# A change to a kernel

A Trainium2 kernel in Tile. Each change is traced through the code before it is run; then its result is given, and at the end why.

## The inputs

The reference program's inputs, by name, type and shape:

~~~text
L0_attn_x: float32 [2, 2048, 256]
L0_attn_means: float32 [8, 256]
L0_attn_prompt_weight: float32 [16, 256]
L0_attn_x_proj_weight: float32 [64, 256]
L0_attn_dt_projs_weight: float32 [256, 32]
L0_attn_dt_projs_bias: float32 [256]
L0_attn_A_logs: float32 [256, 16]
L0_attn_Ds: float32 [256]
L0_ffn_w_gate: float32 [256, 8]
L0_ffn_w1: float32 [8, 256, 512]
L0_ffn_w3: float32 [8, 256, 512]
L0_ffn_w2: float32 [8, 512, 256]
~~~

## The kernel

This version passes the check below. Parts that the changes do not touch are left out, as marked.

~~~python
from contextlib import ExitStack
import concourse.bass as bass
import concourse.tile as tile
from concourse import mybir
from concourse._compat import with_exitstack
from concourse.ap import dram_disjoint_views
from concourse.masks import make_identity, make_upper_triangular
F32 = mybir.dt.float32
BF16 = mybir.dt.bfloat16
I32 = mybir.dt.int32
AF = mybir.ActivationFunctionType
ALU = mybir.AluOpType
AX = mybir.AxisListType
PSUM = bass.MemoryType.PSUM
DRAM = bass.MemoryType.DRAM
P = 128
CH = 512
LN_EPS = 1e-5
NORM_EPS_SQ = 1e-24
LOWEST = -3.0e38
LOG1P = (
    (1.0093577, 1.1060627), (-0.08225194, 3.2574694), (-1.424736, 2.702104), (-2.321687, 0.43240654),
# ... lines 23 to 25 left out
def scan_moe_kernel(
# ... lines 27 to 31 left out
    x_proj_wT: bass.AP,
    dt_wT: bass.AP,
    dt_bias: bass.AP,
    a_logs: bass.AP,
# ... lines 36 to 39 left out
):
    nc = tc.nc
    B, L, D = x.shape
    E = w_up.shape[0]
    K = choosers.shape[2] - E
    NS = prompt_wT.shape[1]
    R = dt_wT.shape[0]
    H = w_down.shape[2] * P // D
    J = L // P
    ND = D // P
    NH = H // P
    NCH = L // CH
    JC = CH // P
    XP = R + 2 * NS
    TS = P
    NT = (2 * B * L - E) // TS + E
    SH = 4
    BJ = B * J
    assert K == E == 8 and R == 32 and L % CH == 0 and H == CH
    NQ = 4
    Q = NS // NQ
    G = P // Q
    assert Q * G == P and G == 32
    cst = ctx.enter_context(tc.tile_pool(name="cst", bufs=1))
    lst = ctx.enter_context(tc.tile_pool(name="lst", bufs=4))
    pre = ctx.enter_context(tc.tile_pool(name="pre", bufs=4))
    prep = ctx.enter_context(tc.tile_pool(name="prep", bufs=2))
    scn = ctx.enter_context(tc.tile_pool(name="scn", bufs=2))
    ffn = ctx.enter_context(tc.tile_pool(name="ffn", bufs=2))
    ps_s = ctx.enter_context(tc.tile_pool(name="ps_s", bufs=1, space=PSUM))
    ps_t = ctx.enter_context(tc.tile_pool(name="ps_t", bufs=2, space=PSUM))
    ps_h = ctx.enter_context(tc.tile_pool(name="ps_h", bufs=1, space=PSUM))
    ps_m = ctx.enter_context(tc.tile_pool(name="ps_m", bufs=2, space=PSUM))
    front = ctx.enter_context(ExitStack())
    tok = front.enter_context(tc.tile_pool(name="tok", bufs=8))
    sml = front.enter_context(tc.tile_pool(name="sml", bufs=1))
    dram = ctx.enter_context(tc.tile_pool(name="dram", bufs=1, space=DRAM))
    w_row = cst.tile([P, NT], I32, name="w_row")
    line_of = [cst.tile([P, J], I32, name=f"line_of{b}") for b in range(B)]
    token_of = cst.tile([P, NT], I32, name="token_of")
    first = [cst.tile([K, NCH], F32, name=f"first{b}") for b in range(B)]
    last = [cst.tile([K, NCH], F32, name=f"last{b}") for b in range(B)]
    ROWS = B * L + TS
    xn_d = dram.tile([ROWS, D + SH], F32, name="xn")
    acc_d = dram.tile([ROWS, D], F32, name="acc")
    bc_d = [
        [dram.tile([2 * NS, CH], F32, name=f"bc{b}_{c}") for c in range(NCH)] for b in range(B)
# ... lines 87 to 89 left out
    KE = K + E
    chosen_by = cst.tile([P, ND, KE], F32, name="chosen_by")
    nc.sync.dma_start(chosen_by, choosers)
    assert KE <= G
    x_rows = [x[b].rearrange("(p j) d -> p j d", j=J) for b in range(B)]
    def load_x(b: int, j0: int, pool=tok):
        xt = pool.tile([P, JC, D + SH], F32, tag="tok", name="xt")
        nc.sync.dma_start(xt[:, :, 0:D], x_rows[b][:, j0 : j0 + JC, :])
        return xt
    xts = [load_x(b, j0) for b in range(B) for j0 in range(0, J, JC)]
    ident = cst.tile([P, P], F32, name="ident")
    make_identity(nc, ident)
    for xt in xts:
        nc.gpsimd.memset(xt[:, :, D:], 0.0)
    before = cst.tile([P, P], F32, name="before")
    make_upper_triangular(nc, before, val=1.0, diag=False)
    ones = cst.tile([P, P], F32, name="ones")
    nc.vector.memset(ones, 1.0)
    mask = cst.tile([P, G], F32, name="mask")
    nc.vector.tensor_reduce(mask, ident.rearrange("p (t n) -> p t n", n=Q), AX.X, ALU.add)
    idx_l = sml.tile([P, BJ, K], F32, name="idx_l")
    nc.gpsimd.iota(
        idx_l, pattern=[[0, BJ], [1, K]], base=-K, channel_multiplier=0,
        allow_small_or_imprecise_dtypes=True,
    )
    BK = B * K
    idx_m = sml.tile([P, BK, J], F32, name="idx_m")
    nc.gpsimd.iota(
        idx_m.rearrange("p (b k) j -> p b k j", b=B), pattern=[[0, B], [1, K], [0, J]], base=-K,
        channel_multiplier=0, allow_small_or_imprecise_dtypes=True,
    )
    keep = sml.tile([P, BK, J], F32, name="keep")
    nc.vector.memset(keep, 1.0)
    nc.vector.memset(keep[:, :, 0:1], 0.0)
    keep2 = sml.tile([P, E, BJ], F32, name="keep2")
    nc.vector.memset(keep2, 1.0)
    nc.vector.memset(keep2[:, :, 0:1], 0.0)
    idx_t = cst.tile([P, NT], F32, name="idx_t")
    nc.gpsimd.iota(
        idx_t, pattern=[[1, NT]], base=0, channel_multiplier=0,
        allow_small_or_imprecise_dtypes=True,
    )
    LC = 8
    idx_p = cst.tile([P, P, LC], BF16, name="idx_p")
    nc.gpsimd.iota(
        idx_p, pattern=[[1, P], [0, LC]], base=0, channel_multiplier=0,
        allow_small_or_imprecise_dtypes=True,
    )
    part_p = cst.tile([P, B], F32, name="part_p")
    nc.gpsimd.iota(
        part_p, pattern=[[P, B]], base=0, channel_multiplier=1, allow_small_or_imprecise_dtypes=True
    )
    part_j = cst.tile([P, J], BF16, name="part_j")
    nc.gpsimd.iota(
        part_j, pattern=[[1, J]], base=1, channel_multiplier=0, allow_small_or_imprecise_dtypes=True
    )
    spare = cst.tile([P, 1], F32, name="spare")
    nc.gpsimd.iota(
        spare, pattern=[[0, 1]], base=B * L + 1, channel_multiplier=1,
        allow_small_or_imprecise_dtypes=True,
    )
    log1p_a = cst.tile([P, len(LOG1P)], F32, name="log1p_a")
    for i, (a, _) in enumerate(LOG1P):
        nc.vector.memset(log1p_a[:, i : i + 1], a)
    zero = cst.tile([P, D + SH], F32, name="zero")
    nc.vector.memset(zero, 0.0)
    te8 = cst.tile([P, NT], F32, name="te8")
    row_p = cst.tile([P, 1], F32, name="row_p")
    nc.gpsimd.iota(
        row_p, pattern=[[0, 1]], base=0, channel_multiplier=1, allow_small_or_imprecise_dtypes=True
    )
    NW = 3
    w13_sb = [cst.tile([P, 2 * ND * H], F32, name=f"w13_{i}") for i in range(NW - 1)]
    w2_sb = [cst.tile([P, NH * D], F32, name=f"w2_{i}") for i in range(NW - 1)]
    at = cst.tile([K, CH], F32, name="at")
    nc.gpsimd.iota(
        at, pattern=[[1, CH]], base=0, channel_multiplier=0, allow_small_or_imprecise_dtypes=True
    )
    begins = cst.tile([K, NCH], F32, name="begins")
    nc.gpsimd.iota(
        begins, pattern=[[-CH, NCH]], base=0, channel_multiplier=0,
        allow_small_or_imprecise_dtypes=True,
    )
    pwT = cst.tile([P, ND, NS], F32, name="pwT")
    nc.sync.dma_start(pwT, prompt_wT.rearrange("(h p) s -> p h s", p=P))
    xpT = cst.tile([P, ND, XP], F32, name="xpT")
    nc.sync.dma_start(xpT, x_proj_wT.rearrange("(h p) c -> p h c", p=P))
    dtT = cst.tile([R, D], F32, name="dtT")
    nc.sync.dma_start(dtT, dt_wT)
    bias = cst.tile([P, ND], F32, name="bias")
    nc.sync.dma_start(bias, dt_bias)
    dcol = cst.tile([P, ND], F32, name="dcol")
    nc.sync.dma_start(dcol, ds_)
    na = cst.tile([P, ND, NS], F32, name="na")
    nc.sync.dma_start(na, a_logs)
    nc.sync.dma_start(xn_d[B * L :, :], zero)
    nc.sync.dma_start(acc_d[B * L :, :], zero[:, 0:D])
    def rsqrt(r, v, shape):
        guess = sml.tile(shape, I32, tag="rs_g", name="rs_g")
        nc.vector.tensor_scalar(guess, v[:].bitcast(I32), 1, None, ALU.logical_shift_right)
        nc.vector.tensor_scalar(
            r[:].bitcast(I32), guess, -1.0, float(0x5F3759DF), ALU.mult, ALU.add
        )
        t = sml.tile(shape, F32, tag="rs_t", name="rs_t")
        for _ in range(3):
            nc.vector.scalar_tensor_tensor(t, v, -0.5, r, ALU.mult, ALU.mult)
            nc.vector.tensor_mul(t, t, r)
            nc.vector.scalar_tensor_tensor(r, t, 1.5, r, ALU.add, ALU.mult)
    sq = sml.tile([P, ND, K], F32, tag="sq_m", name="sq_m")
    nc.vector.tensor_mul(sq, chosen_by[:, :, 0:K], chosen_by[:, :, 0:K])
    pk = ps_m.tile([P, KE + K], F32, tag="m", name="pk")
    for h in range(ND):
        nc.tensor.matmul(pk[:, 0:KE], lhsT=ones, rhs=chosen_by[:, h, :], start=h == 0, stop=h == ND - 1)
    for h in range(ND):
        nc.tensor.matmul(pk[:, KE:], lhsT=ones, rhs=sq[:, h, :], start=h == 0, stop=h == ND - 1)
    chooser = cst.tile([P, ND, G], F32, name="chooser")
    nc.vector.memset(chooser, 0.0)
    nc.vector.scalar_tensor_tensor(
        chooser[:, :, 0:KE], pk[:, 0:KE].unsqueeze(1).to_broadcast([P, ND, KE]), -1.0 / D, chosen_by, ALU.mult,
        ALU.add,
    )
    m_len = sml.tile([P, K], F32, tag="m_len", name="m_len")
    nc.vector.tensor_scalar_max(m_len, pk[:, KE:], NORM_EPS_SQ)
    m_scale = sml.tile([P, K], F32, tag="m_scale", name="m_scale")
    rsqrt(m_scale, m_len, [P, K])
    def small_weights():
        diag = cst.tile([P, ND, P], F32, name="diag")
        for h in range(ND):
            nc.vector.tensor_scalar(diag[:, h, :], ident, dcol[:, h : h + 1], None, ALU.mult)
        cp = cst.tile([K, XP], F32, name="cp")
        nc.vector.memset(cp, 0.0)
        pc = ps_m.tile([K, NS], F32, tag="m", name="pc")
        for h in range(ND):
            nc.tensor.matmul(
                pc, lhsT=chosen_by[:, h, 0:K], rhs=pwT[:, h, :], start=h == 0, stop=h == ND - 1
            )
        nc.vector.tensor_copy(cp[:, R + NS :], pc)
        nc.scalar.activation(na, na, AF.Exp)
        nc.vector.tensor_scalar_mul(na, na, -1.0)
        return diag, cp
    def over(v, last_dim):
        return v.unsqueeze(2).to_broadcast([P, v.shape[1], last_dim])
    def first_of_max(v, m, i):
        n = v.shape[1]
        nc.vector.tensor_reduce(m, v, AX.X, ALU.max)
        c = sml.tile([P, n, K], F32, tag="fm_c", name="fm_c", bufs=2)
        nc.vector.tensor_tensor(c, v, over(m, K), ALU.is_equal)
        nc.vector.tensor_mul(c, c, idx_l[:, 0:n, :])
        nc.vector.tensor_reduce(i, c, AX.X, ALU.min)
    def list_tokens(place, of_batch, width: int, tag: str, factors, between=()):
        n = place.shape[1]
        lo_hi = []
        for what, op, by in (("lo", ALU.bitwise_and, P - 1), ("hi", ALU.logical_shift_right, 7)):
            v = lst.tile([P, n], I32, tag=f"{tag}i", name="v", bufs=1)
            nc.vector.tensor_scalar(v, place, by, None, op)
            f = lst.tile([P, n], BF16, tag=f"{tag}{what}", name="f", bufs=1)
            nc.vector.tensor_copy(f, v)
            lo_hi.append(f)
        lo, hi = lo_hi
        pl = ps_m.tile([P, 2, width], F32, tag="m", name="pl")
        for m in range(n // LC):
            own = slice(m * LC, (m + 1) * LC)
            one, num = factors(width)
            nc.vector.tensor_tensor(
                one, idx_p, lo[:, own].unsqueeze(1).to_broadcast([P, P, LC]), ALU.is_equal
            )
            nc.vector.tensor_tensor(
                num[:, 2], idx_p[:, 0:width, :], hi[:, own].unsqueeze(1).to_broadcast([P, width, LC]),
                ALU.is_equal,
            )
            b = of_batch[m]
            j0 = m * LC % J
            nc.scalar.activation(num[:, 0], num[:, 2], AF.Copy, scale=part_p[:, b : b + 1])
            nc.vector.tensor_mul(
                num[:, 1], num[:, 2],
                part_j[:, j0 : j0 + LC].unsqueeze(1).to_broadcast([P, width, LC]),
            )
            for i in range(LC):
                nc.tensor.matmul(
                    pl, lhsT=one[:, :, i], rhs=num[:, 0:2, :, i],
                    start=m == 0 and i == 0, stop=m == n // LC - 1 and i == LC - 1,
# ... lines 271 to 273 left out
        by_p = lst.tile([P, width], F32, tag=f"{tag}h", name="by_p", bufs=1)
        nc.vector.tensor_scalar_mul(by_p, pl[:, 0, :], float(J))
        tokens = lst.tile([P, width], F32, tag=f"{tag}t", name="tokens", bufs=1)
        nc.vector.tensor_add(tokens, by_p, pl[:, 1, :])
        return tokens
    def front_factors(width: int):
        one = tok.tile([P, P, LC], BF16, tag="tok", name="one")
        num = tok.tile([P, 3, width, LC], BF16, tag="tok", name="num")
        return one, num
    def late_factors(width: int):
        one = lst.tile([P, P, LC], BF16, tag="one", name="one", bufs=1)
        num = lst.tile([P, 3, width, LC], BF16, tag="num", name="num", bufs=1)
        return one, num
    by_chooser = [ps_h.tile([P, CH], F32, tag=f"h{b}", name="by_chooser") for b in range(B)]
    scores = [ps_s.tile([P, JC, JC, G], F32, tag=f"y{b}", name="scores") for b in range(B)]
    st = sml.tile([P, BJ, 6], F32, tag="st", name="st")
    xTs = {}
    def take_stats(k: int):
        for i in range(JC):
            nc.vector.bn_stats(st[:, k * JC + i, :], xts[k][:, i, 0:D])
    def turn_rows(k: int):
        xTs[k] = prep.tile([P, ND, CH], F32, tag="du" if k % 2 else "dl", name="xT")
        for h in range(ND):
            pool, tag = ((ps_m, "m"), (ps_t, "t"))[h]
            pt = pool.tile([P, JC, P], F32, tag=tag, name="pt_x")
            for i in range(JC):
                nc.tensor.transpose(pt[:, i, :], xts[k][:, i, h * P : (h + 1) * P], ident)
            nc.scalar.copy(xTs[k][:, h, :], pt.rearrange("p i t -> p (i t)"))
    def score(ks):
        for h in range(ND):
            for k in ks:
                b, r0 = k * JC // J, k % (J // JC) * G
                nc.tensor.matmul(
                    by_chooser[b][r0 : r0 + G, :], lhsT=chooser[:, h, :], rhs=xTs[k][:, h, :],
                    start=h == 0, stop=h == ND - 1,
                )
    def turn_scores(b: int):
        scT = scn.tile([P, CH], F32, tag="ht", name="scT", bufs=4)
        nc.scalar.copy(scT, by_chooser[b])
        for i in range(JC):
            nc.tensor.transpose(scores[b][:, :, i, :], scT[:, i * P : (i + 1) * P], ident)
    def of_batch(b: int):
        return scores[b].rearrange("p a i c -> p (a i) c")
    def find_norm():
        nm = sml.tile([P, BJ], F32, tag="nm", name="nm")
        nc.vector.tensor_add(nm, st[:, :, 1], st[:, :, 4])
        nc.vector.tensor_scalar_mul(nm, nm, -0.5)
        df = sml.tile([P, BJ], F32, tag="df", name="df")
        nc.vector.tensor_sub(df, st[:, :, 1], st[:, :, 4])
        nc.vector.tensor_mul(df, df, df)
        ve = sml.tile([P, BJ], F32, tag="ve", name="ve")
# ... lines 325 to 327 left out
        rstd = sml.tile([P, BJ], F32, tag="rstd", name="rstd")
        rsqrt(rstd, ve, [P, BJ])
        nr = sml.tile([P, BJ], F32, tag="nr", name="nr")
# ... lines 331 to 349 left out
    def sort_tokens():
        sc = sml.tile([P, BJ, K], F32, tag="sc", name="sc")
        for b in range(B):
            nc.vector.tensor_tensor(
                sc[:, b * J : (b + 1) * J, :], of_batch(b)[:, :, 0:K],
                m_scale.unsqueeze(1).to_broadcast([P, J, K]), ALU.mult,
            )
        bm = sml.tile([P, BJ], F32, tag="bm", name="bm")
        bk = sml.tile([P, BJ], F32, tag="bk", name="bk")
        first_of_max(sc, bm, bk)
        oh = sml.tile([P, BK, J], F32, tag="both", name="oh")
        nc.vector.tensor_tensor(
            oh.rearrange("p (b k) j -> p b k j", b=B), idx_m.rearrange("p (b k) j -> p b k j", b=B),
            bk.rearrange("p (b j) -> p b j", b=B).unsqueeze(2).to_broadcast([P, B, K, J]),
            ALU.is_equal,
        )
        cum = sml.tile([P, BK, J], F32, tag="cum2", name="cum")
        nc.vector.tensor_tensor_scan(
            cum.rearrange("p k j -> p (k j)"), keep.rearrange("p k j -> p (k j)"),
            oh.rearrange("p k j -> p (k j)"), 0.0, ALU.mult, ALU.add,
        )
        tot = sml.tile([P, BK], F32, tag="tot", name="tot")
        nc.vector.tensor_copy(tot, cum[:, :, J - 1])
        pn = ps_m.tile([P, 2 * BK + B], F32, tag="m", name="pn")
        nc.tensor.matmul(pn[:, 0:BK], lhsT=before, rhs=tot, start=True, stop=True)
        nc.tensor.matmul(pn[:, BK : 2 * BK], lhsT=ones, rhs=tot, start=True, stop=True)
        for b in range(B):
            nc.tensor.matmul(
                pn[0:K, 2 * BK + b : 2 * BK + b + 1], lhsT=tot[:, b * K : (b + 1) * K],
                rhs=ones[:, 0:1], start=True, stop=True,
            )
        cnt = sml.tile([P, BK], F32, tag="cnt", name="cnt")
        nc.vector.tensor_copy(cnt, pn[:, BK : 2 * BK])
        base = sml.tile([P, BK], F32, tag="base", name="base")
        for b in range(B):
            own = slice(b * K, (b + 1) * K)
            nc.vector.tensor_tensor_scan(
                base[:, own], ones[:, 0:K], cnt[:, own], 0.0, ALU.mult, ALU.add
            )
        nc.vector.tensor_sub(base, base, cnt)
        nc.vector.scalar_tensor_tensor(base, base, -1.0, pn[:, 0:BK], ALU.add, ALU.add)
        cntT = sml.tile([K, B], F32, tag="cntT", name="cntT")
        nc.vector.tensor_copy(cntT, pn[0:K, 2 * BK : 2 * BK + B])
        po = ps_m.tile([K, B], F32, tag="m", name="po")
        nc.tensor.matmul(po, lhsT=before[0:K, 0:K], rhs=cntT, start=True, stop=True)
        fst = sml.tile([K, B], F32, tag="fst", name="fst")
        nc.vector.tensor_copy(fst, po)
        nc.vector.tensor_tensor(cum, cum, over(base, J), ALU.add)
        nc.vector.tensor_mul(cum, cum, oh)
        posf = sml.tile([P, BJ], F32, tag="posf", name="posf")
        nc.vector.tensor_reduce(
            posf.rearrange("p (b j) -> p b j", b=B),
            cum.rearrange("p (b k) j -> p b j k", b=B), AX.X, ALU.add,
        )
        pos = cst.tile([P, BJ], I32, name="pos")
        nc.vector.tensor_copy(pos, posf)
        for b in range(B):
            nc.vector.tensor_scalar(first[b], begins, fst[:, b : b + 1], None, ALU.add)
            nc.vector.tensor_scalar(last[b], first[b], cntT[:, b : b + 1], None, ALU.add)
        return pos
    def list_rows(b: int, pos):
        own = slice(b * J, (b + 1) * J)
        tokens = list_tokens(
            pos[:, own], [b] * (J // LC), J, "s", late_factors
        )
        nc.vector.tensor_scalar(line_of[b], tokens, -1.0, None, ALU.add)
    lg = sml.tile([P, BJ, E], F32, tag="lg", name="lg")
    oh_e = sml.tile([P, 2, BJ, E], F32, tag="oh", name="oh_e")
    best = [sml.tile([P, BJ], F32, tag=f"best{i}", name="best") for i in range(2)]
    which = [sml.tile([P, BJ], F32, tag=f"which{i}", name="which") for i in range(2)]
    both = sml.tile([P, E, BJ], F32, tag="both", name="both")
    def choose(b: int):
        own = slice(b * J, (b + 1) * J)
# ... lines 423 to 437 left out
    def route():
# ... lines 439 to 441 left out
        cum = sml.tile([P, E, BJ], F32, tag="cum2", name="cum2")
# ... lines 443 to 446 left out
        tot = sml.tile([P, E], F32, tag="tot2", name="tot2")
        nc.vector.tensor_copy(tot, cum[:, :, BJ - 1])
        pn = ps_m.tile([P, 2 * E], F32, tag="m", name="pn2")
# ... lines 450 to 452 left out
        n_i = sml.tile([P, E], I32, tag="n_i", name="n_i")
        nc.vector.tensor_scalar(n_i, pn[:, E:], float(TS - 1), None, ALU.add)
        nc.vector.tensor_scalar(
            n_i, n_i, TS.bit_length() - 1, None, ALU.logical_shift_right
        )
        nt = sml.tile([P, E], F32, tag="nt", name="nt")
        nc.vector.tensor_copy(nt, n_i)
        end = sml.tile([P, E], F32, tag="end", name="end")
        nc.vector.tensor_tensor_scan(end, ones[:, 0:E], nt, 0.0, ALU.mult, ALU.add)
        base = sml.tile([P, E], F32, tag="base2", name="base2")
        nc.vector.tensor_sub(base, end, nt)
        nc.vector.tensor_scalar(base, base, float(TS), -1.0, ALU.mult, ALU.add)
        nc.vector.tensor_add(base, base, pn[:, 0:E])
        nc.vector.tensor_tensor(cum, cum, over(base, BJ), ALU.add)
        at = sml.tile([P, 2, BJ, E], F32, tag="at", name="at_slot")
        for i in range(2):
            nc.vector.tensor_mul(at[:, i], oh[:, i], cum.rearrange("p e j -> p j e"))
        sf = sml.tile([P, 2, BJ], F32, tag="sf", name="sf")
        nc.vector.tensor_reduce(sf, at, AX.X, ALU.add)
        slot = sml.tile([P, 2 * BJ], I32, tag="slot", name="slot")
        nc.vector.tensor_copy(slot, sf.rearrange("p i j -> p (i j)"))
        def find_weights():
            ge = sml.tile([P, NT, E], F32, tag="ge", name="ge")
# ... lines 476 to 478 left out
            te = sml.tile([P, NT], F32, tag="te", name="te")
            nc.vector.tensor_reduce(te, ge, AX.X, ALU.add)
            nc.vector.tensor_scalar_min(te, te, float(E - 1))
            nc.vector.tensor_scalar(te8, te, -float(E), None, ALU.add)
            held = sml.tile([P, NT], F32, tag="held", name="held")
            nc.vector.memset(held[:, 0:NW], 0.0)
            nc.vector.tensor_tensor(held[:, NW:], te[:, NW:], te[:, : NT - NW], ALU.is_equal)
            nc.vector.tensor_scalar(held, held, float(E * P), row_p, ALU.mult, ALU.add)
            nc.vector.scalar_tensor_tensor(w_row, te, float(P), held, ALU.mult, ALU.add)
            for t in tiles[: NW - 1]:
                t.load_up()
                t.load_down()
        def find_shares():
            share = sml.tile([P, BJ, SH], F32, tag="share", name="share")
# ... lines 493 to 501 left out
            for b in range(B):
                nc.sync.dma_start(
                    xn_d[b * L : (b + 1) * L, D:].rearrange("(p j) c -> p j c", j=J),
                    share[:, b * J : (b + 1) * J, :],
                )
        tokens = list_tokens(
            slot, [m * LC // J % B for m in range(2 * BJ // LC)], NT, "e", front_factors,
            [lambda: None, find_weights, lambda: None, find_shares],
        )
        none = sml.tile([P, NT], F32, tag="none", name="none")
        nc.vector.tensor_scalar(none, tokens, 0.0, spare, ALU.is_equal, ALU.mult)
        nc.vector.scalar_tensor_tensor(token_of, tokens, -1.0, none, ALU.add, ALU.add)
    def gather_scan(b: int, c: int):
        xs = pre.tile([P, JC, D + SH], F32, tag="tok", name="xs")
        for i in range(JC):
            q = c * JC + i
            nc.gpsimd.indirect_dma_start(
                out=xs[:, i, :], out_offset=None, in_=xn_d,
                in_offset=bass.IndirectOffsetOnAxis(ap=line_of[b][:, q : q + 1], axis=0),
            )
        return xs
    class Piece:
        def __init__(self, b: int, c: int):
            self.b, self.c = b, c
            self.zs, self.ys, self.bts = [None] * NQ, [None] * ND, [None] * NQ
        def gather(self):
            self.xs = gather_scan(self.b, self.c)
        def turn(self, h: int):
            if h == 0:
                self.u = pre.tile([P, ND, CH], F32, tag="tok", name="u")
            pt = ps_m.tile([P, JC, P], F32, tag="m", name="pt_u")
            for i in range(JC):
                nc.tensor.transpose(pt[:, i, :], self.xs[:, i, h * P : (h + 1) * P], ident)
            nc.scalar.copy(self.u[:, h, :], pt.rearrange("p i t -> p (i t)"))
        def find_members(self):
            b, c = self.b, self.c
            self.member = scn.tile([K, CH], F32, tag="member", name="member", bufs=1)
            nc.vector.tensor_scalar(self.member, at, first[b][:, c : c + 1], None, ALU.is_ge)
            nc.vector.scalar_tensor_tensor(
                self.member, at, last[b][:, c : c + 1], self.member, ALU.is_lt, ALU.mult
            )
        def project(self, h: int):
            if h == 0:
                self.px = ps_m.tile([XP, CH], F32, tag="m", name="px")
            nc.tensor.matmul(
                self.px, lhsT=xpT[:, h, :], rhs=self.u[:, h, :], start=h == 0, stop=False
            )
        def end_projection(self):
            nc.tensor.matmul(self.px, lhsT=cp, rhs=self.member, start=False, stop=True)
            self.xd = prep.tile([XP, CH], F32, tag="xd", name="xd")
            nc.scalar.copy(self.xd, self.px)
            nc.sync.dma_start(bc_d[self.b][self.c], self.xd[R:XP, :])
        def load_z(self, q: int):
            z = scn.tile([P, CH // G, G], F32, tag=f"z{q}", name="z", bufs=1)
            rows = bc_d[self.b][self.c][NS + q * Q : NS + (q + 1) * Q, :]
            nc.sync.dma_start(
                z.rearrange("p a t -> p (a t)"),
                rows.unsqueeze(0).to_broadcast([G, Q, CH]),
            )
            self.zs[q] = z
        def mask_z(self, q: int):
            z = self.zs[q]
            nc.vector.tensor_mul(z, z, mask.unsqueeze(1).to_broadcast([P, CH // G, G]))
        def load_b(self, q: int):
            bt = scn.tile([P, Q, CH], F32, tag="b", name="bt")
            nc.sync.dma_start(
                bt, bc_d[self.b][self.c][q * Q : (q + 1) * Q, :].partition_broadcast(P)
            )
            self.bts[q] = bt
        def step_size(self, h: int):
            if h == 0:
                self.e = pre.tile([P, ND, CH], F32, tag="tok", name="e")
                self.r = pre.tile([P, ND, CH], F32, tag="tok", name="r")
                self.sq = {}
            pd = ps_m.tile([P, CH], F32, tag="m", name="pd")
            nc.tensor.matmul(
                pd, lhsT=dtT[:, h * P : (h + 1) * P], rhs=self.xd[0:R, :], start=True, stop=True
            )
            nc.scalar.activation(self.e[:, h, :], pd, AF.Abs, bias=bias[:, h : h + 1])
            nc.scalar.activation(self.r[:, h, :], pd, AF.Relu, bias=bias[:, h : h + 1])
            nc.scalar.activation(self.e[:, h, :], self.e[:, h, :], AF.Exp, scale=-1.0)
        def square(self, h: int, i: int):
            self.sq[h, i] = scn.tile([P, CH], F32, tag="sq", name="sq", bufs=3)
            nc.scalar.activation(
                self.sq[h, i], self.e[:, h, :], AF.Square, bias=log1p_a[:, i : i + 1]
            )
        def series(self, h: int, i: int):
            if h == 0 and i == 0:
                self.dl = prep.tile([P, ND, CH], F32, tag="dl", name="dl")
                self.du = prep.tile([P, ND, CH], F32, tag="du", name="du")
            dl = self.dl[:, h, :]
            if i < len(LOG1P):
                nc.vector.scalar_tensor_tensor(
                    dl, self.sq.pop((h, i)), LOG1P[i][1], dl if i else self.e[:, h, :],
                    ALU.add, ALU.mult,
                )
            elif i == len(LOG1P):
                nc.vector.scalar_tensor_tensor(
                    dl, dl, LOG1P_C, self.r[:, h, :], ALU.mult, ALU.add
                )
            else:
                nc.vector.tensor_mul(self.du[:, h, :], dl, self.u[:, h, :])
        def begin(self, h: int):
            y = ps_s.tile([P, JC, P], F32, tag=f"y{h}", name=f"y{h}")
            for i in range(JC):
                nc.tensor.matmul(
                    y[:, i, :], lhsT=self.u[:, h, i * P : (i + 1) * P], rhs=diag[:, h, :],
                    start=i == 0, stop=False, skip_group_check=True,
                )
            self.ys[h] = y
        def take_sums(self, h: int):
            if h == 0:
                self.yt = late.tile([P, JC, D], F32, tag="yt", name="yt", bufs=2)
            nc.scalar.copy(self.yt[:, :, h * P : (h + 1) * P], self.ys[h])
        def add_sums(self, to):
            add_rows(
                to,
                [
                    (line_of[self.b][:, self.c * JC + i : self.c * JC + i + 1], self.yt[:, i, :])
                    for i in range(JC)
                ],
            )
    carry = cst.tile([P, NQ, ND, Q], F32, name="carry")
    class Step:
        def __init__(self, piece: Piece, q: int, h: int):
            self.piece, self.q, self.h = piece, q, h
            self.da, self.bu, self.ht = [None] * Q, [None] * Q, [None] * JC
        def decay(self, i: int):
            n = self.q * Q + i
            self.da[i] = scn.tile([P, CH], F32, tag="da", name="da", bufs=6)
            nc.scalar.activation(
                self.da[i], self.piece.dl[:, self.h, :], AF.Exp, scale=na[:, self.h, n : n + 1]
            )
        def feed(self, i: int):
            self.bu[i] = scn.tile([P, CH], F32, tag="bu", name="bu", bufs=3)
            nc.vector.tensor_mul(
                self.bu[i], self.piece.du[:, self.h, :], self.piece.bts[self.q][:, i, :]
            )
        def scan(self, i: int):
            p, q, h = self.piece, self.q, self.h
            if i == 0:
                self.hs = late.tile([P, CH, Q], F32, tag="hs", name="hs", bufs=3)
            start = carry[:, q, h, i : i + 1] if p.c else 0.0
            nc.vector.tensor_tensor_scan(
                self.hs[:, :, i], self.da[i], self.bu[i], start, ALU.mult, ALU.add
            )
        def keep_last(self):
            if self.piece.c < NCH - 1:
                nc.scalar.copy(carry[:, self.q, self.h, :], self.hs[:, CH - 1, :])
        def turn(self, i: int):
            pt = ps_t.tile([P, P // G, P], F32, tag="t", name="pt_s")
            for j in range(P // G):
                t0 = i * P + j * G
                nc.tensor.transpose(
                    pt[:, j, :], self.hs[:, t0 : t0 + G, :].rearrange("p t n -> p (t n)"), ident
                )
            self.ht[i] = scn.tile([P, P // G, P], F32, tag="ht", name="ht", bufs=4)
            nc.scalar.copy(self.ht[i], pt)
        def contract(self, i: int):
            p, q = self.piece, self.q
            for j in range(P // G):
                nc.tensor.matmul(
                    p.ys[self.h][j * G : (j + 1) * G, i, :],
                    lhsT=p.zs[q][:, i * (P // G) + j, :], rhs=self.ht[i][:, j, :],
                    start=False, stop=q == NQ - 1, skip_group_check=True,
                )
    out_rows = out.rearrange("b l d -> (b l) d")
    after = mybir.DependencyInfo(mybir.DependencyClass.Sync, mybir.DependencyReason.DATA)
    behind = mybir.DependencyInfo(mybir.DependencyClass.NoSync, mybir.DependencyReason.DATA)
    adding = []
    def wait_for_adds(ins):
        for other in adding:
            tc.add_manual_dep(ins, other.name, after, reason="rows added")
    def add_rows(to, parts):
        now = []
        for numbers, rows in parts:
            ins = nc.gpsimd.indirect_dma_start(
                out=to, out_offset=bass.IndirectOffsetOnAxis(ap=numbers, axis=0),
                in_=rows, in_offset=None, compute_op=ALU.add,
            ).ins
            for other in now:
                tc.declare_no_dep(ins, other, reason="different rows")
            wait_for_adds(ins)
            now.append(ins)
        adding[:] = now
    up_rows = w_up.rearrange("e p c -> (e p) c")
    down_rows = w_down.rearrange("e p c -> (e p) c")
    class Tile:
        def __init__(self, t: int):
            self.t = t
        def fetch(self, to, rows):
            nc.gpsimd.indirect_dma_start(
                out=to[self.t % NW], out_offset=None, in_=rows,
                in_offset=bass.IndirectOffsetOnAxis(ap=w_row[:, self.t : self.t + 1], axis=0),
                bounds_check=E * P - 1, oob_is_err=False,
            )
        def load_up(self):
            self.fetch(w13_sb, up_rows)
        def load_down(self):
            self.fetch(w2_sb, down_rows)
        def load_rows(self):
            self.xg = ffn.tile([P, D + SH], F32, tag="xg", name="xg_sb", bufs=4)
            nc.gpsimd.indirect_dma_start(
                out=self.xg, out_offset=None, in_=xn_d,
                in_offset=bass.IndirectOffsetOnAxis(ap=token_of[:, self.t : self.t + 1], axis=0),
            )
        def turn(self):
            xg = self.xg
            pt = ps_m.tile([P, ND, P], F32, tag="m", name="pt_g")
            for h in range(ND):
                nc.tensor.transpose(pt[:, h, :], xg[:, h * P : (h + 1) * P], ident)
            self.xT = ffn.tile([P, ND, TS], F32, tag="xT", name="xT")
            nc.scalar.copy(self.xT, pt)
            self.own = ffn.tile([P, 1], F32, tag="own", name="own", bufs=6)
            nc.vector.scalar_tensor_tensor(
                self.own, xg[:, D : D + 1], te8[:, self.t : self.t + 1], xg[:, D + 2 : D + 3],
                ALU.is_equal, ALU.mult,
            )
            nc.vector.tensor_add(self.own, self.own, xg[:, D + 1 : D + 2])
        def up(self, i: int):
            wk = w13_sb[self.t % NW][:, i * ND * H : (i + 1) * ND * H].rearrange(
                "p (h f) -> p h f", h=ND
            )
            p = ps_h.tile([P, NH, TS], F32, tag=f"h{i}", name=f"p{i}_ps")
            for f in range(NH):
                for h in range(ND):
                    nc.tensor.matmul(
                        p[:, f, :], lhsT=wk[:, h, f * P : (f + 1) * P], rhs=self.xT[:, h, :],
                        start=h == 0, stop=h == ND - 1,
                    )
            if i == 0:
                self.p1 = p
                self.s = ffn.tile([P, NH, TS], F32, tag="t", name="t_sb")
                nc.scalar.activation(self.s, p, AF.Tanh, scale=0.5)
            else:
                self.p3 = p
        def silu(self):
            nc.vector.scalar_tensor_tensor(self.s, self.s, 1.0, self.p1, ALU.add, ALU.mult)
        def gate(self):
            self.g = ffn.tile([P, NH, TS], F32, tag="g", name="g")
            nc.vector.scalar_tensor_tensor(self.g, self.s, 0.5, self.p3, ALU.mult, ALU.mult)
        def down(self):
            w2 = w2_sb[self.t % NW].rearrange("p (f d) -> p f d", f=NH)
            py = ps_m.tile([P, D], F32, tag="m", name="py")
            for f in range(NH):
                nc.tensor.matmul(
                    py, lhsT=self.g[:, f, :], rhs=w2[:, f, :], start=f == 0, stop=f == NH - 1
                )
            yo = ffn.tile([P, D], F32, tag="yo", name="yo", bufs=3)
            nc.scalar.activation(yo, py, AF.Copy, scale=self.own)
            add_rows(acc_d, [(token_of[:, self.t : self.t + 1], yo)])
    pieces = [Piece(b, c) for b in range(B) for c in range(NCH)]
    tiles = [Tile(t) for t in range(NT)]
    n_x = len(xts)
    acc_rows = [(acc_d[r : r + CH, :], x.rearrange("b l d -> (b l) d")[r : r + CH, :]) for r in range(0, B * L, CH)]
    def begin_sums(k: int):
        nc.sync.dma_start(*acc_rows[k])
    for k in range(n_x):
        take_stats(k)
# ... lines 761 to 770 left out
    for k in range(n_x - 1):
        normalize(k, True)
    for b in range(B):
        choose(b)
# ... lines 775 to 777 left out
    for t in tiles[:NW]:
        t.load_rows()
    pos = sort_tokens()
    diag, cp = small_weights()
    front.close()
    late = ctx.enter_context(tc.tile_pool(name="late", bufs=1))
    w13_sb.append(late.tile([P, 2 * ND * H], F32, name=f"w13_{NW - 1}"))
    w2_sb.append(late.tile([P, NH * D], F32, name=f"w2_{NW - 1}"))
    tiles[NW - 1].load_up()
    tiles[NW - 1].load_down()
    NSUB = Q
    steps = [Step(p, q, h) for p in pieces for q in range(NQ) for h in range(ND)]
    SP_ = NQ * ND
    later = {}
    now = 0
    def vector_work(t: int):
        for when in sorted(later):
            later[when] = [(u, do) for u, do in later[when] if u > t or do()]
    def part_up(t: int, i: int):
        def do():
            vector_work(t - 1)
            tiles[t].up(i)
            later.setdefault(now + 2, []).append((t, tiles[t].silu if i == 0 else tiles[t].gate))
            if i == 1 and t + NW < NT:
                tiles[t + NW].load_up()
        return do
    def part_down(t: int):
        def do():
            if t + 2 < NT:
                turn_tile(t + 2)
            vector_work(t)
            tiles[t].down()
            if t + NW < NT:
                tiles[t + NW].load_down()
        return do
    def turn_tile(t: int):
        tiles[t].turn()
        if t + NW < NT:
            tiles[t + NW].load_rows()
# ... lines 817 to 825 left out
    def first_series(h: int):
        for i in range(len(LOG1P) + 2):
            if i < len(LOG1P):
                p.square(h, i)
            p.series(h, i)
    lead = [
        [lambda: list_rows(0, pos)], [p.gather], [], [], [], [lambda: p.turn(0)],
        [lambda: p.turn(1), p.find_members],
        [lambda: p.project(0), lambda: p.project(1), p.end_projection],
        [lambda: p.load_b(0), *(lambda q=q: p.load_z(q) for q in range(NQ)), lambda: p.step_size(0)],
        [lambda: p.step_size(1), lambda: first_series(0)], [lambda: first_series(1)],
        [lambda: p.begin(0), lambda: p.begin(1)], [lambda: p.mask_z(0)],
    ]
    ahead = len(lead)
    for n, more in enumerate(lead):
# ... lines 841 to 844 left out
        for _, do in later.pop(now, []):
# ... lines 846 to 853 left out
    on_pe, on_dve = [0.0] * n_all, [0.0] * n_all
    def at_place(step: int, place: int, do, pe: float = 0.0, dve: float = 0.0):
        step, place = step + place // NSUB, place % NSUB
        plan.setdefault((step, place), []).append(do)
        on_pe[step * NSUB + place] += pe
        on_dve[step * NSUB + place] += dve
    for n, p in enumerate(pieces):
        s0 = n * SP_
        for q in range(1, NQ):
            at_place(max(s0 + 2 * q - 3, 0), NSUB - 1 if n or q > 1 else 0, lambda p=p, q=q: p.load_b(q))
        if n:
            s1 = s0 - SP_
            at_place(max(s1 - 1, 0), 1 if n > 1 else 0, p.gather)
            for h in range(ND):
                at_place(s1 + 1, 2 + h, lambda p=p, h=h: p.turn(h), 0.5)
                at_place(s1 + 2, 1 + 2 * h, lambda p=p, h=h: p.project(h), 0.95)
                at_place(s1 + 3 + h, 2 - 2 * h, lambda p=p, h=h: p.step_size(h), 1.0)
                for i, place in enumerate(((17, 18, 20, 21, 23, 25), (19, 22, 24, 26, 28, 30))[h]):
                    if i < len(LOG1P):
                        at_place(s1, place - 2, lambda p=p, h=h, i=i: p.square(h, i))
                    at_place(s1, place, lambda p=p, h=h, i=i: p.series(h, i), 0.0, 0.6)
            at_place(s1 + 2, 0, p.find_members, 0.0, 1.2)
            at_place(s1 + 3, 0, p.end_projection, 0.95)
            for q, load, use in ((0, 16, 22), (1, 20, 27), (2, 29, 33), (3, 37, 41)):
                at_place(s1, load, lambda p=p, q=q: p.load_z(q))
                at_place(s1, use, lambda p=p, q=q: p.mask_z(q), 0.0, 0.6)
            at_place(s1 + 5, NSUB - 1, lambda p=p: p.load_b(0))
            at_place(s0, 3, lambda p=p: p.begin(0), 0.9)
            at_place(s0 + 1, 1, lambda p=p: p.begin(1), 0.9)
        s2 = s0 + SP_
        to = acc_d if n + 1 < len(pieces) else out_rows
        at_place(s2, 0, lambda p=p: p.take_sums(0))
        at_place(s2, 3, lambda p=p: p.take_sums(1))
        at_place(s2 + (n + 1 < len(pieces)), 0 if n + 1 < len(pieces) else 3, lambda p=p, to=to: p.add_sums(to))
    at_place(2, 3, lambda: list_rows(1, pos), 2.5, 4.0)
    for q in range(1, NQ):
        at_place(2 * q - 1, 2, lambda q=q: pieces[0].mask_z(q), 0.0, 0.6)
    for n in range(NSUB * len(steps)):
        on_dve[n] += 1.75
        if n >= NSUB:
            on_pe[n] += (0.0, 0.9, 0.9, 1.1)[n % NSUB]
    PART, PART_DVE = 2.05, 0.5
    left = len(jobs) - ahead
    ratio = (sum(on_pe[:n_places]) + left * PART) / (sum(on_dve[:n_places]) + left * PART_DVE)
    pe_now = dve_now = 0.0
    copied = False
    for k in range(len(steps) + 1):
        step = steps[k] if k < len(steps) else None
        before_ = steps[k - 1] if k else None
        for i in range(NSUB):
            if step:
# ... lines 905 to 911 left out
            if before_:
                if i == 0:
                    before_.keep_last()
                elif i < 3:
                    before_.turn(2 * i - 2)
                    before_.turn(2 * i - 1)
                else:
                    for n in range(JC):
                        before_.contract(n)
# ... lines 921 to 935 left out
            if given == len(jobs) and not copied:
                copied = True
                for r0 in range(0, B * L, L):
                    wait_for_adds(
                        nc.sync.dma_start(out_rows[r0 : r0 + L, :], acc_d[r0 : r0 + L, :]).ins
                    )
    assert not plan and not later and copied
    order = {}
    for ins in traced[start_of_order:]:
        if ins.engine in order:
            tc.add_manual_dep(ins, order[ins.engine].name, behind, reason="in the order of the text")
# ... lines 947 to 951 left out
):
# ... lines 953 to 955 left out
    def columns(v):
        v = np.asarray(v)
        return v.reshape(-1, P, *v.shape[1:]).swapaxes(0, 1)
    def rows(w):
        w = np.asarray(w)
        return w.reshape(w.shape[0], -1, P, w.shape[2]).swapaxes(1, 2).reshape(w.shape[0], P, -1)
# ... lines 962 to 975 left out
    args = [
        nc.dram_tensor(k, v.shape, mybir.dt.from_np(v.dtype), kind="ExternalInput").ap()
# ... lines 978 to 980 left out
    args.append(nc.dram_tensor("out_0_dram", shape, F32, kind="ExternalOutput").ap())
# ... lines 982 to 986 left out
~~~

## The check

Each version is built for the chip and then run in the instruction-level simulator with its race detector on. The run must end, and the outputs must be finite and agree with the reference within bounds. A version can fail by a data race, a semaphore race, a deadlock, NaN or inf, wrong values, a read of memory that it has not written, or a refusal by the build. The simulator fills memory that was never written with NaN and refuses most reads of bytes that still belong to an earlier tile. Tile gives a tile its slot at its first write; tiles of one tag take their slots in the order in which the code first writes them, while other ready work may be reordered; a deadlock over slots is found when the kernel is built. The race detector takes semaphore waits and drains, with what follows from them, as order. Queue order serves between TensorE's matmuls and transposes, except in the row-tile case below; on another engine it does not order a compute instruction's write after an earlier compute instruction's read, whatever the distance. It also counts as data races, when nothing orders them, two engines on one PSUM bank and 32-partition quadrant, reads included; two matmuls from different row tiles of one tiling mode into one bank and quadrant; and two Pool instructions in which different Q7 cores both read or both write the same 16 partitions, the cores being counted from each operand's start partition. A wait on an engine's compute instruction covers its earlier compute instructions. Most reads of SBUF or PSUM bytes last written under another tensor's name are refused, padding included.

## Change 1, to the kernel above

~~~diff
--- before.py
+++ after.py
@@ -54,6 +54,7 @@
     TS = P
     NT = (2 * B * L - E) // TS + E
     SH = 4
+    HC = CH // 2
     BJ = B * J
     assert K == E == 8 and R == 32 and L % CH == 0 and H == CH
     NQ = 4
@@ -174,8 +175,9 @@
     nc.sync.dma_start(pwT, prompt_wT.rearrange("(h p) s -> p h s", p=P))
     xpT = cst.tile([P, ND, XP], F32, name="xpT")
     nc.sync.dma_start(xpT, x_proj_wT.rearrange("(h p) c -> p h c", p=P))
-    dtT = cst.tile([R, D], F32, name="dtT")
-    nc.sync.dma_start(dtT, dt_wT)
+    dtT = cst.tile([XP + R, D], F32, name="dtT")
+    for t in range(2):
+        nc.sync.dma_start(dtT[t * XP : t * XP + R, :], dt_wT)
     bias = cst.tile([P, ND], F32, name="bias")
     nc.sync.dma_start(bias, dt_bias)
     dcol = cst.tile([P, ND], F32, name="dcol")
@@ -213,9 +215,6 @@
     m_scale = sml.tile([P, K], F32, tag="m_scale", name="m_scale")
     rsqrt(m_scale, m_len, [P, K])
     def small_weights():
-        diag = cst.tile([P, ND, P], F32, name="diag")
-        for h in range(ND):
-            nc.vector.tensor_scalar(diag[:, h, :], ident, dcol[:, h : h + 1], None, ALU.mult)
         cp = cst.tile([K, XP], F32, name="cp")
         nc.vector.memset(cp, 0.0)
         pc = ps_m.tile([K, NS], F32, tag="m", name="pc")
@@ -226,7 +225,7 @@
         nc.vector.tensor_copy(cp[:, R + NS :], pc)
         nc.scalar.activation(na, na, AF.Exp)
         nc.vector.tensor_scalar_mul(na, na, -1.0)
-        return diag, cp
+        return cp
     def over(v, last_dim):
         return v.unsqueeze(2).to_broadcast([P, v.shape[1], last_dim])
     def first_of_max(v, m, i):
@@ -542,15 +541,25 @@
             )
         def project(self, h: int):
             if h == 0:
-                self.px = ps_m.tile([XP, CH], F32, tag="m", name="px")
-            nc.tensor.matmul(
-                self.px, lhsT=xpT[:, h, :], rhs=self.u[:, h, :], start=h == 0, stop=False
-            )
+                self.px = ps_m.tile([2 * XP, HC], F32, tag="m", name="px")
+            for t in range(2):
+                nc.tensor.matmul(
+                    self.px[t * XP : (t + 1) * XP, :], lhsT=xpT[:, h, :],
+                    rhs=self.u[:, h, t * HC : (t + 1) * HC], start=h == 0, stop=False,
+                )
         def end_projection(self):
-            nc.tensor.matmul(self.px, lhsT=cp, rhs=self.member, start=False, stop=True)
-            self.xd = prep.tile([XP, CH], F32, tag="xd", name="xd")
+            for t in range(2):
+                nc.tensor.matmul(
+                    self.px[t * XP : (t + 1) * XP, :], lhsT=cp,
+                    rhs=self.member[:, t * HC : (t + 1) * HC], start=False, stop=True,
+                )
+            self.xd = prep.tile([2 * XP, HC], F32, tag="xd", name="xd")
             nc.scalar.copy(self.xd, self.px)
-            nc.sync.dma_start(bc_d[self.b][self.c], self.xd[R:XP, :])
+            for t in range(2):
+                nc.sync.dma_start(
+                    bc_d[self.b][self.c][:, t * HC : (t + 1) * HC],
+                    self.xd[t * XP + R : (t + 1) * XP, :],
+                )
         def load_z(self, q: int):
             z = scn.tile([P, CH // G, G], F32, tag=f"z{q}", name="z", bufs=1)
             rows = bc_d[self.b][self.c][NS + q * Q : NS + (q + 1) * Q, :]
@@ -568,17 +577,24 @@
                 bt, bc_d[self.b][self.c][q * Q : (q + 1) * Q, :].partition_broadcast(P)
             )
             self.bts[q] = bt
+        def size_products(self):
+            self.pd = [ps_m.tile([P, ND, HC], F32, tag="m", name="pd") for _ in range(2)]
+            for h in range(ND):
+                for t in range(2):
+                    nc.tensor.matmul(
+                        self.pd[t][:, h, :], lhsT=dtT[t * XP : t * XP + R, h * P : (h + 1) * P],
+                        rhs=self.xd[t * XP : t * XP + R, :], start=True, stop=True,
+                    )
         def step_size(self, h: int):
             if h == 0:
                 self.e = pre.tile([P, ND, CH], F32, tag="tok", name="e")
                 self.r = pre.tile([P, ND, CH], F32, tag="tok", name="r")
                 self.sq = {}
-            pd = ps_m.tile([P, CH], F32, tag="m", name="pd")
-            nc.tensor.matmul(
-                pd, lhsT=dtT[:, h * P : (h + 1) * P], rhs=self.xd[0:R, :], start=True, stop=True
-            )
-            nc.scalar.activation(self.e[:, h, :], pd, AF.Abs, bias=bias[:, h : h + 1])
-            nc.scalar.activation(self.r[:, h, :], pd, AF.Relu, bias=bias[:, h : h + 1])
+            for t in range(2):
+                pd = self.pd[t][:, h, :]
+                own = slice(t * HC, (t + 1) * HC)
+                nc.scalar.activation(self.e[:, h, own], pd, AF.Abs, bias=bias[:, h : h + 1])
+                nc.scalar.activation(self.r[:, h, own], pd, AF.Relu, bias=bias[:, h : h + 1])
             nc.scalar.activation(self.e[:, h, :], self.e[:, h, :], AF.Exp, scale=-1.0)
         def square(self, h: int, i: int):
             self.sq[h, i] = scn.tile([P, CH], F32, tag="sq", name="sq", bufs=3)
@@ -601,11 +617,14 @@
                 )
             else:
                 nc.vector.tensor_mul(self.du[:, h, :], dl, self.u[:, h, :])
+        def scale(self, h: int):
+            self.ud = scn.tile([P, CH], F32, tag="sq", name="ud", bufs=3)
+            nc.scalar.activation(self.ud, self.u[:, h, :], AF.Copy, scale=dcol[:, h : h + 1])
         def begin(self, h: int):
             y = ps_s.tile([P, JC, P], F32, tag=f"y{h}", name=f"y{h}")
             for i in range(JC):
                 nc.tensor.matmul(
-                    y[:, i, :], lhsT=self.u[:, h, i * P : (i + 1) * P], rhs=diag[:, h, :],
+                    y[:, i, :], lhsT=self.ud[:, i * P : (i + 1) * P], rhs=ident, is_transpose=True,
                     start=i == 0, stop=False, skip_group_check=True,
                 )
             self.ys[h] = y
@@ -778,7 +797,7 @@
     for t in tiles[:NW]:
         t.load_rows()
     pos = sort_tokens()
-    diag, cp = small_weights()
+    cp = small_weights()
     front.close()
     late = ctx.enter_context(tc.tile_pool(name="late", bufs=1))
     w13_sb.append(late.tile([P, 2 * ND * H], F32, name=f"w13_{NW - 1}"))
@@ -832,9 +851,9 @@
         [lambda: list_rows(0, pos)], [p.gather], [], [], [], [lambda: p.turn(0)],
         [lambda: p.turn(1), p.find_members],
         [lambda: p.project(0), lambda: p.project(1), p.end_projection],
-        [lambda: p.load_b(0), *(lambda q=q: p.load_z(q) for q in range(NQ)), lambda: p.step_size(0)],
+        [lambda: p.load_b(0), *(lambda q=q: p.load_z(q) for q in range(NQ)), p.size_products, lambda: p.step_size(0)],
         [lambda: p.step_size(1), lambda: first_series(0)], [lambda: first_series(1)],
-        [lambda: p.begin(0), lambda: p.begin(1)], [lambda: p.mask_z(0)],
+        [lambda: p.scale(0), lambda: p.begin(0)], [lambda: p.scale(1), lambda: p.begin(1), lambda: p.mask_z(0)],
     ]
     ahead = len(lead)
     for n, more in enumerate(lead):
@@ -864,22 +883,25 @@
         if n:
             s1 = s0 - SP_
             at_place(max(s1 - 1, 0), 1 if n > 1 else 0, p.gather)
+            at_place(s1 + 3, 2, p.size_products, 1.2)
             for h in range(ND):
                 at_place(s1 + 1, 2 + h, lambda p=p, h=h: p.turn(h), 0.5)
-                at_place(s1 + 2, 1 + 2 * h, lambda p=p, h=h: p.project(h), 0.95)
-                at_place(s1 + 3 + h, 2 - 2 * h, lambda p=p, h=h: p.step_size(h), 1.0)
+                at_place(s1 + 2, 1 + 2 * h, lambda p=p, h=h: p.project(h), 0.5)
+                at_place(s1 + 3, 2 + h, lambda p=p, h=h: p.step_size(h))
                 for i, place in enumerate(((17, 18, 20, 21, 23, 25), (19, 22, 24, 26, 28, 30))[h]):
                     if i < len(LOG1P):
                         at_place(s1, place - 2, lambda p=p, h=h, i=i: p.square(h, i))
                     at_place(s1, place, lambda p=p, h=h, i=i: p.series(h, i), 0.0, 0.6)
             at_place(s1 + 2, 0, p.find_members, 0.0, 1.2)
-            at_place(s1 + 3, 0, p.end_projection, 0.95)
+            at_place(s1 + 3, 0, p.end_projection, 0.5)
             for q, load, use in ((0, 16, 22), (1, 20, 27), (2, 29, 33), (3, 37, 41)):
                 at_place(s1, load, lambda p=p, q=q: p.load_z(q))
                 at_place(s1, use, lambda p=p, q=q: p.mask_z(q), 0.0, 0.6)
             at_place(s1 + 5, NSUB - 1, lambda p=p: p.load_b(0))
-            at_place(s0, 3, lambda p=p: p.begin(0), 0.9)
-            at_place(s0 + 1, 1, lambda p=p: p.begin(1), 0.9)
+            for h in range(ND):
+                at_place(s0 - 1 + h, 3 if h == 0 else 0, lambda p=p, h=h: p.scale(h))
+            at_place(s0, 3, lambda p=p: p.begin(0), 0.5)
+            at_place(s0 + 1, 1, lambda p=p: p.begin(1), 0.5)
         s2 = s0 + SP_
         to = acc_d if n + 1 < len(pieces) else out_rows
         at_place(s2, 0, lambda p=p: p.take_sums(0))
~~~

### Trace

1. Hunks in order.
   - `HC = CH // 2` = 256 is new.
   - `dtT` grows to `[XP + R, D]` and is loaded by two DMAs.
   - `diag` leaves `small_weights`, which now returns only `cp`.
   - `project` / `end_projection`: `px` becomes `[2 * XP, HC]` (tag "m") and `xd` becomes `[2 * XP, HC]`; two DMAs go to `bc_d`.
   - `size_products` is new and takes two "m" tiles `pd`; `step_size` reads them by halves.
   - `scale` is new and writes `self.ud` (tag "sq", bufs=3).
   - `begin` transposes `self.ud` instead of multiplying `self.u` by `diag`.
   - Call site: `cp = small_weights()`.
   - Lead list: `size_products` and `scale` are added.
   - Steady plan: `project`, `end_projection`, `size_products`, `step_size`, `scale` and `begin` get new places or weights.

2. Constants. G = 32, so Q = 4, NS = 16, XP = 32 + 32 = 64 and 2*XP = 128. `scores` is `[P, JC, JC, G]` with `(a i)` = J, so J = 16, L = 2048, NCH = 4. B is 2 (two lists, `list_rows(1, pos)`), so there are 8 pieces. SP_ = NQ*ND = 8 steps per piece and NSUB = 4 places per step. ND = 2 (two-element tuples indexed by h), D = 256.

3. `dtT` is `[96, 256]`. The DMAs write partitions 0..31 and 64..95; 32..63 stay unwritten. The readers are `dtT[t * XP : t * XP + R, ...]`, that is 0..31 and 64..95. No unwritten byte is read, and bytes per partition do not grow.

4. `px`: 256 fp32 is 1 KiB, one bank. t=0 writes partitions 0..63, t=1 writes 64..127. Could the second `start=True` wipe the first group? The Trainium skill's PSUM page gives the clear as bank × quadrants written: t=0 clears quadrants 0 and 1, t=1 clears 2 and 3. Each half gets h=0 (start), h=1, then `cp` with start False, stop True. `cp` is `[8, 64]` at row 0 for both halves, with `member[:, 0:256]` and `[:, 256:512]`. No two different row tiles of one mode meet here.

5. `xd`: the copy takes all 128 partitions, every one of them written. The DMAs read partitions 32..63 into columns 0..255 and 96..127 into 256..511. The 32 rows match `bc_d` with 2*NS = 32, so `load_z` and `load_b` see a full `[32, 512]`.

6. `size_products`: each `pd` is `[P, 2, 256]` fp32 = 2 KiB, exactly one bank. t=0 uses row tile 0 into `pd[0]`, t=1 uses row tile 64 into `pd[1]`. Different row tiles therefore land in different banks. Both operands start at partition 0, or both at 64. Within a bank, h=1's start clears bits, not h=0's data, and neither column range accumulates further. Both halves of e and r are filled before Exp reads `self.e[:, h, :]`.

7. Slots of "m": `ps_m` has bufs=2, and both `pd` tiles live until `step_size(1)`. Could another "m" user fall between? In the plan, `size_products` and `step_size(0)` are at (s1+3, 2) and `step_size(1)` is at (s1+3, 3). No planned "m" user comes between them. A `part_down` there would take `pt_g` or `py`, whose ACT reader precedes `step_size(1)` in the text order, and that would close a cycle.

8. Can a job fall there? The job lines are left out. The weights give a hint. At place 2, from piece 2 on, PE gets 0.9 + 1.2 = 2.1 against DVE 1.75, with a ratio near 1, so PE does not fall behind there and a balancing rule has little cause to add a job. Place 3 (1.1 against 1.75) could call for one, before or after the planned work. In the lead, the gap between entries 8 and 9 carries one unseen job. The cycle stays possible but is not shown.

9. `begin` as a transpose: `lhsT=self.ud[...]`, `rhs=ident`, fp32, gives ud.T, tokens by channels, the same shape as u.T @ diag. i=0 starts and clears the bank's bits; i=1..3 find clear bits and overwrite. Will `contract` with `start=False` then add? The PSUM page reports that an fp32 transpose does set the bits, unlike a 2-byte one, so the sums land on top. This closes for the operation itself.

10. `scale`: `self.ud` is `[P, CH]`, one attribute per piece without an index h. `AF.Copy` with a per-partition scale gives `dcol * u` for channel block h. In the lead the order is `scale(0)`, `begin(0)`, then `scale(1)`, `begin(1)`. Piece 0 is right.

11. Steady plan: `at_place(s0 - 1 + h, 3 if h == 0 else 0, ... p.scale(h))`.
    - Piece 1, s0 = 8: `scale(0)` at (7, 3), `scale(1)` at (8, 0), `begin(0)` at (8, 3), `begin(1)` at (9, 1).
    - Piece 4, s0 = 32: (31, 3), (32, 0), (32, 3), (33, 1).
    - Piece 7, s0 = 56: (55, 3), (56, 0), (56, 3), (57, 1).

    Which `self.ud` does `begin(0)` read? `scale(1)` has already run `self.ud = scn.tile(...)`, so the Python attribute names the h=1 tile. `begin(0)` transposes `dcol[:, 1] * u[:, 1, :]` into y0.

12. Does anything else save h=0? `begin` has only `lhsT=self.ud[:, i * P : (i + 1) * P]`, and no second reader holds the first tile. The h=0 product is never read. `self.ys[0]` then receives the scan sums of block 0 plus the skip term of block 1. `take_sums(0)` copies it into `yt[:, :, 0:128]`, and `add_sums` adds it to the output. Seven of the eight pieces have a wrong skip term in channels 0..127. The data are finite and synchronised, so no detector objects.

13. "sq" slots: the squares of a piece end before place 30 of s1, and `scale(0)` is at s1 place 31. The two `ud` tiles fit in 3 slots, and the h=1 tile is freed after `begin(1)`. The next piece's first square is at place 15 of its own s1, which is later. No slot cycle arises here, and no released tile is read.

14. Other removals: `diag` has no remaining reader and `dcol` is loaded by DMA. `self.u` is still live until the last `scale`, and `series` also reads it.

15. Weighing: the mismatch in step 11 is fixed by printed numbers and occurs on every schedule. The "m" cycle of step 8 would be met earlier, at the build, but depends on unseen job placement that the weights make less likely. The forecast is finite but wrong values in the first half of the channels, from piece 1 on.

Verdict before the run: it gives wrong values (chance of passing: 3 in 100).

### Result

The version deadlocked.

~~~text
DeadlockException: Deadlock detected!
Tile pt_g_1670 (needed by I-1671, InstMatmult from kernel.py::731) is waiting for a slot of tag 'm' of pool 'ps_m' (bufs=2); all of that tag's slots are held by pd_1656, pd_1657.
Tile z_1880 (needed by I-1881, InstDMACopy from kernel.py::566) is waiting for a slot of tag 'z1' of pool 'scn' (bufs=1); all of that tag's slots are held by z_1024.
If the tiles on a line above must be live at the same time, raise bufs= for their tag or give some of them another tag.
  line 1004, in kernel: with tile.TileContext(nc) as tc:
~~~

## Trying a fix

Steps 7 and 8 found it: pd_1656 and pd_1657 hold both "m" slots until step_size(1), and the text puts pt_g_1670 before it. z_1880 likely queues behind. Both step_size calls must directly follow size_products, lead included. Step 11's overwritten ud needs one tile per h.

~~~diff
--- before.py
+++ after.py
@@ -524,4 +524,5 @@
             self.b, self.c = b, c
             self.zs, self.ys, self.bts = [None] * NQ, [None] * ND, [None] * NQ
+            self.ud = [None] * ND
         def gather(self):
             self.xs = gather_scan(self.b, self.c)
@@ -619,11 +620,11 @@
                 nc.vector.tensor_mul(self.du[:, h, :], dl, self.u[:, h, :])
         def scale(self, h: int):
-            self.ud = scn.tile([P, CH], F32, tag="sq", name="ud", bufs=3)
-            nc.scalar.activation(self.ud, self.u[:, h, :], AF.Copy, scale=dcol[:, h : h + 1])
+            self.ud[h] = scn.tile([P, CH], F32, tag="sq", name="ud", bufs=3)
+            nc.scalar.activation(self.ud[h], self.u[:, h, :], AF.Copy, scale=dcol[:, h : h + 1])
         def begin(self, h: int):
             y = ps_s.tile([P, JC, P], F32, tag=f"y{h}", name=f"y{h}")
             for i in range(JC):
                 nc.tensor.matmul(
-                    y[:, i, :], lhsT=self.ud[:, i * P : (i + 1) * P], rhs=ident, is_transpose=True,
+                    y[:, i, :], lhsT=self.ud[h][:, i * P : (i + 1) * P], rhs=ident, is_transpose=True,
                     start=i == 0, stop=False, skip_group_check=True,
                 )
@@ -852,6 +853,6 @@
         [lambda: p.turn(1), p.find_members],
         [lambda: p.project(0), lambda: p.project(1), p.end_projection],
-        [lambda: p.load_b(0), *(lambda q=q: p.load_z(q) for q in range(NQ)), p.size_products, lambda: p.step_size(0)],
-        [lambda: p.step_size(1), lambda: first_series(0)], [lambda: first_series(1)],
+        [lambda: p.load_b(0), *(lambda q=q: p.load_z(q) for q in range(NQ)), p.size_products, lambda: p.step_size(0), lambda: p.step_size(1)],
+        [lambda: first_series(0)], [lambda: first_series(1)],
         [lambda: p.scale(0), lambda: p.begin(0)], [lambda: p.scale(1), lambda: p.begin(1), lambda: p.mask_z(0)],
     ]
@@ -888,5 +889,5 @@
                 at_place(s1 + 1, 2 + h, lambda p=p, h=h: p.turn(h), 0.5)
                 at_place(s1 + 2, 1 + 2 * h, lambda p=p, h=h: p.project(h), 0.5)
-                at_place(s1 + 3, 2 + h, lambda p=p, h=h: p.step_size(h))
+                at_place(s1 + 3, 2, lambda p=p, h=h: p.step_size(h))
                 for i, place in enumerate(((17, 18, 20, 21, 23, 25), (19, 22, 24, 26, 28, 30))[h]):
                     if i < len(LOG1P):
~~~

If the left-out loop runs one place's list without a job inside it, no other "m" tile comes between size_products and the last read of pd, so pt_g can wait for finished reads. Two ud tiles fit the three "sq" slots: scale comes at places 31 and 32 counted from s1, begin at 35 and 37, the next square at 47. The fp32 transposes must still leave written-bits on which contract adds; this first full run tests that. Chance of passing: 77 in 100.

The patched version passed the check.

The pass confirms the slot and `ud` repairs together, neither alone; no chip ran it. The patch cures the fault and gives up only the spread of `step_size` over two places. "Both step_size calls must directly follow size_products, lead included" is too strong: only an "m" tile that ScalarE must wait for ahead of the last read of `pd` has to stay out, and the failing message names no lead `pd`. The job's position and the contiguous place list were guesses at left-out lines.

## Why change 1 failed

The case turns on two rules. A tag's slot passes on only after the last reader of its tile, and the edges with reason "in the order of the text" keep each engine to the order of the code. A reader that stands behind the waiting tile's own copy therefore closes a cycle. The first rule is Tile's: a slot is released only after every access to its tile. The second is printed at the kernel's end. The lines that place the job are left out, but the message's numbers place it, if tiles and instructions share one count, as `pt_g_1670` and I-1671 suggest. Between `pd_1657` and `pt_g_1670` there are twelve numbers. The four products, `e` and `r` and the ten activations of both `step_size` calls would need sixteen, so `pt_g` was taken before `step_size(1)` was complete.

Before the change each `pd` was taken and fully read within one `step_size` call, so no place boundary was crossed with it.

The second fault has its own rule: a Python attribute names the last tile assigned to it. No run showed it alone. The old `diag` was indexed by h, so it could not go astray.

On a chip. The build stops while the instructions are being ordered, so no program exists and nothing reaches a chip.

The trace in hindsight. Step 7 had the exact cycle: "A `part_down` there would take `pt_g` or `py`". Step 8 played it down with "a balancing rule has little cause to add a job" at place 2, though it granted that place 3 could take one "before or after the planned work".

The printed `pe_now = dve_now = 0.0` and the whole-plan `ratio` suggest a running balance, not a local one. NT = 8184 // 128 + 8 = 71 tiles share the lead and at most 64 × 4 = 256 places, and most `part_down` calls run `turn_tile`. Seven pieces open the window, so the build depended on every such `part_down` missing it. Step 15 then put a run-time fault above one that the build meets first.

The wrong-values fault of steps 11 and 12 is real by the code, but the build refused the failing version, so it never ran to show it. The patched version lacks it, with one `self.ud[h]` for each block.

To carry over. When a change makes tiles fill every slot of a shared tag and spreads their reads over several planned calls, check whether any job placed between those calls takes the same tag, with its reader, or anything that waits for it, ahead of the later reads in a forced engine order.
